# A change to a kernel

A Trainium2 kernel in raw Bass. Each change is traced through the code before it is run; then its result is given, and at the end why.

## The inputs

From the reference program:

~~~python
kernel_name = 'mk_gnn_resnorm_d4_gnn_r32_69cb88'
~~~

The reference program's inputs, by name, type and shape:

~~~text
x: float32 [3125, 128]
src: int32 [103125]
dst: int32 [103125]
edge_weight: float32 [103125]
L0_gnn_weight: float32 [128, 128]
L0_gnn_b: float32 [128]
L1_gnn_W: float32 [128, 128]
L1_gnn_att_src: float32 [4, 32]
L1_gnn_att_dst: float32 [4, 32]
L1_gnn_gat_bias: float32 [128]
L1_gnn_skip_W: float32 [128, 128]
L1_gnn_skip_b: float32 [128]
L1_gnn_ln_g: float32 [128]
L1_gnn_ln_b: float32 [128]
L2_gnn_Wq: float32 [128, 128]
L2_gnn_Wk: float32 [128, 128]
L2_gnn_Wv: float32 [128, 128]
L2_gnn_Wo: float32 [128, 128]
L3_gnn_w1_l: float32 [128, 256]
L3_gnn_w1_r: float32 [128, 256]
L3_gnn_b1: float32 [256]
L3_gnn_w2_l: float32 [256, 128]
L3_gnn_w2_r: float32 [256, 128]
L3_gnn_b2: float32 [128]
~~~

## The kernel

This version passes the check below. Parts that the changes do not touch are left out, as marked.

~~~python
from contextlib import ExitStack
import concourse.bass as bass
from concourse import mybir
F32 = mybir.dt.float32
BF16 = mybir.dt.bfloat16
I32 = mybir.dt.int32
I16 = mybir.dt.int16
ALU = mybir.AluOpType
ACT = mybir.ActivationFunctionType
AX_X = mybir.AxisListType.X
P = 128
N = 3125
D = 128
E = 103125
NT = -(-N // P)
NP = NT * P
REST = N - (NT - 1) * P
BANK = 512
CW = 400
NCW = NP // CW
HALF = NP // 2
HB = NCW // 2
UN = 5
HEADS = 4
PAIR = 64
C = D // HEADS
NCH = -(-E // P)
ECT = -(-NCH // P)
# ... lines 29 to 33 left out
SL = NP // HI
KEYS = WD * HI
LW = 8
LAPS = 4 * (NP // (4 * WD * LW))
# ... lines 38 to 43 left out
UNROLL = 4
EARLY = 2
# ... lines 46 to 106 left out
def edge_tables(nc, k):
    with ExitStack() as ctx:
        def sb(name, shape, dt=F32):
            return ctx.enter_context(nc.sbuf_tensor(name, shape, dt))
        def sem(name):
            return ctx.enter_context(nc.semaphore(name))
        BT = WT // BATCHES
        BW = BT * P
# ... lines 115 to 118 left out
        pair = sb("pair", [P, ECT, P, 2])
# ... lines 120 to 140 left out
        own = sb("own", [P, WT, 2 * P])
# ... lines 142 to 145 left out
        end = sb("end", [P, WT])
        crowd = sb("crowd", [P, WT])
        first = sb("first", [P, WT])
        more = sb("more", [P, WT])
        past = sb("past", [P, WT])
        before = sb("before", [P, WT])
        nought = sb("nought", [P, 2 * (NP - ROWS) * NP // P])
        ps = ctx.enter_context(nc.psum_tensor("ps_tab", [P, 8, BANK], F32))
# ... lines 154 to 169 left out
        def _(sp):
# ... lines 171 to 184 left out
            sp.dma_start(k.X[0:REST, NT - 1, :], k.x[(NT - 1) * P:N, :]).then_inc(x_in, 16)
# ... lines 186 to 189 left out
            sp.dma_start(k.pairs_d[0:2 * WHOLE * P].rearrange("(t p e) -> p t e", p=P, e=2 * P),
                         pair[:, 0:ECT - 1].rearrange("p t e v -> p t (e v)")).then_inc(pair_out, 16)
            sp.dma_start(k.pairs_d[2 * WHOLE * P:2 * NCH * P].rearrange("(p e) -> p e", e=2 * P),
                         pair[0:NCH - WHOLE, ECT - 1].rearrange("p e v -> p (e v)")).then_inc(pair_out, 16)
# ... lines 194 to 196 left out
        def _(pool):
# ... lines 198 to 205 left out
            pool.memset(k.ident[:, :], 0.0).then_inc(consts, 1)
# ... lines 207 to 242 left out
        def _(dve):
            count = [0]
            def step(ins):
                count[0] += 1
                ins.then_inc(dve_done, 1)
                dve.wait_ge(dve_done, count[0])
# ... lines 249 to 269 left out
            def place(b):
# ... lines 271 to 278 left out
                dve.tensor_scalar(held_i[:, ts], held[:, ts], 2.0, None, ALU.mult).then_inc(starts_ready, 1)
# ... lines 280 to 285 left out
            def unpack_near(b):
                cols = slice(b * BW, (b + 1) * BW)
# ... lines 288 to 313 left out
        def _(pe):
# ... lines 315 to 331 left out
            def turn_own(b):
                pe.wait_ge(k.own_in[b], 16 * BT)
                for i, v in enumerate((1, 0)):
# ... lines 335 to 339 left out
                    last.then_inc(turned, 1)
# ... lines 341 to 364 left out
        def _(act):
# ... lines 366 to 373 left out
            act.activation(pair[:, :, :, 1], ew[:], ACT.Copy).then_inc(ew_ready, 1)
            for v, column in ((0, k.col_ids), (1, k.col_weight)):
                act.wait_ge(cols_turned, v + 1)
                act.activation(column[:, 0:4 * P], ps[:, 2 + 2 * v, :], ACT.Copy).then_inc(cols_taken, 1)
                act.activation(column[:, 4 * P:ECOL], ps[:, 3 + 2 * v, 0:ECOL - 4 * P], ACT.Copy).then_inc(cols_taken, 1)
# ... lines 379 to 382 left out
            for b in range(BATCHES):
                cols = slice(b * BW, (b + 1) * BW)
                if b == BATCHES - 1:
                    flat_out(1, k.first)
                act.wait_ge(turned, 2 * b + 1)
                act.activation(k.near[:, b * (BW // LW):(b + 1) * (BW // LW), 2, :],
                               ps[:, 7, 0:BW].rearrange("p (a l) -> p a l", l=LW), ACT.Copy)
                act.activation(weight[:, cols], ps[:, 7, 0:BW], ACT.Copy).then_inc(taken, 1)
                act.wait_ge(turned, 2 * b + 2)
                act.activation(ids[:, cols], ps[:, 6, 0:BW], ACT.Copy).then_inc(taken, 1)
            flat_out(2, k.before)
def build_matrices(nc, k):
    with ExitStack() as ctx:
        def sb(name, shape, dt=F32):
            return ctx.enter_context(nc.sbuf_tensor(name, shape, dt))
        def sem(name):
            return ctx.enter_context(nc.semaphore(name))
# ... lines 400 to 406 left out
        ps = ctx.enter_context(nc.psum_tensor("bm_ps", [P, 8, BANK], F32))
        cols_step, reloaded = sem("bm_cols_step"), sem("bm_reloaded")
        used, lows, made, copied, redo_step, redo_made, redo_used, redo_copied, redo_stored = map(
            sem, ("bm_used", "bm_lows", "bm_made", "bm_copied", "bm_redo_step", "bm_redo_made", "bm_redo_used",
                  "bm_redo_copied", "bm_redo_stored"))
        stored = [[sem(f"bm_stored{s}{h}") for h in range(2)] for s in range(2)]
        block = ctx.enter_context(nc.Block())
        WHY = "the tables' ranges lie inside the columns"
        BANKS = 4
        PER_BANK = LW // BANKS
        HALF_BANKS = BANKS // 2
        HALF_LW = LW // 2
        WIDE = 2 * SL
        MOST = LAPS * LW * NCH
        PIECES = (LAPS // UNROLL - 1) // EARLY
# ... lines 422 to 447 left out
        def _(dve):
            dve.sem_inc(redo_used, 1)
            def onehots(lap, u, nth):
# ... lines 451 to 461 left out
                dve.tensor_tensor(planes(2, PARTS)[:, :, 0:KEYS], key.to_broadcast([P, PARTS, LW // 2, 2 * KEYS]),
                                  near(2, PARTS)[:, :, 0:KEYS], ALU.mult).then_inc(made, 1)
# ... lines 464 to 521 left out
        def _(act):
# ... lines 523 to 527 left out
            def copy_out(lap, u, nth):
                act.wait_ge(used, lap + (RING + 1))
                for h in range(2):
                    bank = BANKS * u + HALF_BANKS * h
                    act.wait_ge(stored[u][h], nth * 16 + 16)
                    act.activation(stage[:, u, HALF_LW * h:HALF_LW * (h + 1)].rearrange("p (b w) v c -> p b (w v c)", b=HALF_BANKS),
                                   ps[0:KEYS, bank:bank + HALF_BANKS, 0:PER_BANK * WIDE], ACT.Copy).then_inc(copied, 1)
# ... lines 535 to 547 left out
            def reload_early():
                for t in range(EARLY):
                    act.wait_ge(k.early_in[t], PIECES * 16)
                    load_rows(act, k.pair[:, t, :], k.weight_rs, t).then_inc(reloaded, 16)
# ... lines 552 to 558 left out
        def _(sp):
# ... lines 560 to 565 left out
            def load_early(t, n):
                sp.dma_start(k.pair[:, t, bass.ds(n * PIECE, PIECE)].rearrange("p (t h l) -> p t h l", t=1, l=SL),
                             k.weight_rs[:, t:t + 1, bass.ds(n * (HI // PIECES), HI // PIECES)]).then_inc(k.early_in[t], 16)
# ... lines 569 to 577 left out
def tile_columns(t, width=D, per_bank=4):
    return t // per_bank, (t % per_bank) * width
def flat(ps, columns=NP):
# ... lines 581 to 583 left out
def hold(eng, sem, value, held):
    eng.wait_ge(sem, value)
    eng.sem_inc(held, 1)
class Chain:
    def __init__(self, eng, sem):
        self.eng, self.sem, self.n = eng, sem, 0
    def step(self, ins):
        self.n += 1
        ins.then_inc(self.sem, 1)
        self.eng.wait_ge(self.sem, self.n)
# ... lines 594 to 601 left out
def gcn_gat_rows(nc, k, heads, cols, e, count):
    with ExitStack() as ctx:
        def sb(name, shape, dt=F32):
            return ctx.enter_context(nc.sbuf_tensor(name, shape, dt))
        def sem(name):
            return ctx.enter_context(nc.semaphore(name))
        TWO = 2
        WIDE = TWO * P
        SUPERS = -(-NT // TWO)
        LAST = SUPERS - 1
        RINGS = 6
        BLOCKS = 2
        PIECES = -(-NT // BLOCKS)
        CUT = RINGS * BLOCKS
        ROWS = PAIR + C + 1
        FLOOR = -1.0e29
        WIDTH = D + 4 * HEADS
        GROUPS = ((0, 12), (12, 20), (20, 25))
        PLACES = (((0, 0, 3), (1, 3, 3), (2, 6, 3), (3, 9, 3)), ((4, 12, 3), (5, 15, 3), (6, 18, 2)),
                  ((7, 20, 3), (3, 23, 2)))
# ... lines 622 to 627 stand in the diff
        closed = sb("gr_closed", [P, TWO, NP], BF16)
        big = sb("gr_big", [P, 1])
        src_rows = sb("gr_src_rows", [P, HEADS, NP])
        count_t = sb("gr_count_t", [P, NT, WIDE])
        r = sb("gr_r", [P, TWO, NP])
        wide_watt = sb("gr_wide_watt", [P, HEADS, P])
        e_flat = e[:].rearrange("p t c -> p (t c)")
# ... lines 635 to 640 stand in the diff
        mixed = e_flat[:, (UN + 2) * D:(UN + 4) * D].rearrange("p (s h c) -> p s h c", s=2, c=C)
        ring = [src_rows[:, u, :] for u in range(HEADS)] + [
            count_t[:].rearrange("p t c -> p (t c)")[:, 0:NP]]
        gcn_w = sb("gr_gcn_w", [D, D])
        gcn_bias = sb("gr_gcn_bias", [D, 1])
        mixing = sb("gr_mixing", [D, WIDTH])
        watt = sb("gr_watt", [P, 2 * HEADS])
        eps = sb("gr_eps", [P, 1])
        norm = NormBuffers(sb, "gcn")
        unread = sb("gr_unread", [P, NP], BF16)
        best_u = sb("gr_best_u", [P, TWO, TWO])
        under = sb("gr_under", [P, TWO, TWO])
        bounds_u = sb("gr_bounds_u", [P, 2, HEADS, TWO])
        out_t = sb("gr_out_t", [P, P])
# ... lines 655 to 660 stand in the diff
            sem, ("gr_weights_in", "gr_gcn_left", "gr_gcn_used", "gr_sums_by_act", "gr_sums_by_dve", "gr_layered",
                  "gr_rectified", "gr_turned_h", "gr_normed", "gr_var", "gr_root", "gr_x_ready", "gr_x_turned",
                  "gr_xt_out", "gr_headed", "gr_heads_out", "gr_watt_step", "gr_padded"))
        loaded = [sem(f"gr_loaded{j}") for j in range(TWO)]
        (set_up, looped, masked, bests, small, ranged, turned, raised, weighed, summed, drained, joined, kept, turned_n,
         taken_n, stored, held, opened, levelled,
         held_sp) = map(
            sem, ("gr_set_up", "gr_looped", "gr_masked", "gr_bests", "gr_small", "gr_ranged", "gr_turned", "gr_raised",
                  "gr_weighed", "gr_summed", "gr_drained", "gr_joined", "gr_kept", "gr_turned_n", "gr_taken_n",
                  "gr_stored", "gr_held", "gr_opened", "gr_levelled", "gr_held_sp"))
        node_stored = [sem(f"gr_node_stored{i}") for i in range(TWO)]
        nodes_in, next_in = sem("gr_nodes_in"), sem("gr_next_in")
        block = ctx.enter_context(nc.Block())
        counts_out = k.count_sr.rearrange("(b p) c -> p b c", p=P)
        both = k.ident[0:ROWS, :].rearrange("p (q c) -> p q c", c=PAIR)[:, :, 0:C + 1]
        def need(eng, what, value):
            if not isinstance(value, int) or value > 0:
                eng.wait_ge(what, value)
        def is_super(g, which):
# ... lines 680 to 692 stand in the diff
            work(0)
            with eng.Fori(1, LAST - 1) as g:
# ... lines 695 to 704 stand in the diff
            if h < TWO:
                return g, h + TWO
            return (None if is_super(g, LAST) else g + 1), h - TWO
        def counts_done(g):
            return g * 5 + (2 * width(g) + 1)
        @block.sync
        def _(sp):
            def load(g, j):
                load_rows(sp, count[:, j, :], k.count_rs, g * TWO + j).then_inc(loaded[j], 16)
            def store_node(g, h):
                n = TWO * (C + 1)
                hold(sp, kept, g * HEADS + (h + 1), held_sp)
                sp.dma_start(k.node_d[:, h, bass.ds(g * (TWO * (C + 1)), n)], node[:, h % TWO, 0:n]
                             ).then_inc(node_stored[h % TWO], 16)
            def super_tile(g):
                if not is_super(g, 0):
# ... lines 721 to 733 left out
                sp.dma_start(counts_out[:, :, bass.ds(g * WIDE, w)], count_t[:, :, 0:w]).then_inc(stored, 16)
# ... lines 735 to 755 left out
        def _(pool):
# ... lines 757 to 759 left out
            pool.memset(heads[:], 1.0).then_inc(set_up, 1)
            pool.memset(k.last_node[:], 1.0).then_inc(set_up, 1)
            with pool.Fori(1, NT // UN) as lap:
                for u in range(UN):
                    t = lap * UN + u
                    pool.wait_ge(gcn_used, t + (1 - UN))
                    pool.tensor_copy(left[:, u, :].unsqueeze(1), k.X[:, bass.ds(t, 1), :]).then_inc(gcn_left, 1)
            def super_tile(g):
                for j in range(width(g)):
                    pool.wait_ge(loaded[j], g * 16 + 16)
                    own = count[:, j, bass.ds((g * TWO + j) * P, P)]
                    pool.tensor_tensor(own, own, k.ident[:], ALU.add).then_inc(looped, 1)
# ... lines 772 to 780 left out
        def _(pe):
# ... lines 782 to 804 left out
            def turn_h(j):
                pe.wait_ge(rectified, min(NCW, -(-BANK * (j + 1) // CW)))
                for t in range(PER_BANK * j, min(NT, PER_BANK * (j + 1))):
                    last = pe.transpose(ps[:, j, t % PER_BANK * P:(t % PER_BANK + 1) * P], HT[:, t * P:(t + 1) * P],
                                        k.ident[:])
                last.then_inc(turned_h, 1)
            def turn_x(n):
                pe.wait_ge(x_ready, n + 1)
                for t in range(*GROUPS[n]):
                    b, c = tile_columns(t)
                    last = pe.transpose(ps[:, b, c:c + P], k.X[:, t, :], k.ident[:])
                last.then_inc(x_turned, 1)
            def mix(n):
                pe.wait_ge(xt_out, n + 1)
                for b, first, tiles in PLACES[n]:
                    if first == PLACES[2][1][1]:
                        pe.wait_ge(heads_out, 1)
                    for i in range(tiles):
                        last = pe.matmul(ps[:, b, i * WIDTH:(i + 1) * WIDTH], XT[:, (first + i) * P:(first + i + 1) * P],
                                         mixing[:], start=True, stop=True)
# ... lines 825 to 847 stand in the diff
                for j in range(width(g)):
                    for s in range(blocks):
                        bank = 0 if part == 2 else 3 * j + s // 4
                        c = j * P if part == 2 else s % 4 * P
                        last = pe.transpose(ps[:, bank, c:c + P], count[:, j, (first + s) * P:(first + s + 1) * P],
                                            k.ident[:])
                    if part < 2:
                        last.then_inc(turned_n, 1)
                if part == 2:
                    last.then_inc(turned_n, 1)
            def first_counts(g):
                pe.wait_ge(looped, g * TWO + width(g))
                need(pe, raised, g * (HEADS * PIECES))
                turn_counts(g, 0)
            def other_counts(g):
                pe.wait_ge(raised, g * (HEADS * PIECES) + PIECES)
                turn_counts(g, 1)
            def last_counts(g):
# ... lines 866 to 874 stand in the diff
                u = g * HEADS + h
                pe.wait_ge(weighed, u * 2 + 1)
                need(pe, drained, u)
                for s in range(CUT):
                    gather(g, h, s)
            def gather_chunk(g, h, i):
                if i == RINGS:
                    pe.wait_ge(weighed, (g * HEADS + h) * 2 + 2)
                for s in range(i * BLOCKS, min(NT, (i + 1) * BLOCKS)):
                    last = gather(g, h, s)
                if i == PIECES - 1:
                    last.then_inc(summed, 1)
            def join(g, h):
                u = g * HEADS + h
                pe.wait_ge(drained, u + 1)
                need(pe, kept, u)
                pe.matmul(ps[:, 6, 0:TWO * (C + 1)], out_t[0:ROWS, :], both, start=True, stop=True
                          ).then_inc(joined, 1)
            def super_tile(g):
                for h in range(HEADS):
                    g0, h0 = (g, h - 1) if h else (g - 1, HEADS - 1)
                    before = h > 0 or not is_super(g, 0)
                    for i in range(RINGS):
                        turn_piece(g, h, i)
                    for i in range(RINGS, PIECES):
                        if before:
                            gather_chunk(g0, h0, i)
# ... lines 902 to 907 stand in the diff
                        join(g0, h0)
                    if h == 0:
                        last_counts(g)
                    gather_first(g, h)
            def gather_last(h, first, end):
                u = LAST * HEADS + h
                if first == 0:
# ... lines 915 to 922 stand in the diff
                    last = pe.matmul(ps[0:REST, last_bank(h), 0:C + 1], e[:, s, places(LAST, h)], heads[:, h, s, :],
# ... lines 924 to 948 stand in the diff
                else:
                    pe.wait_ge(rows_kept, rows_parts(h - 1) + n + 1)
                first, end = GROUPS[n]
                for t in range(first, end, PER_BANK):
                    b, c = tile_columns(t)
                    w = min(end - t, PER_BANK) * P
                    last = pe.matmul(ps[:, b, c:c + w], wide_watt[:, h, :], XT[:, t * P:t * P + w], start=True, stop=True)
                last.then_inc(rows_made, 1)
            def early_counts(j):
                pe.wait_ge(looped, j + 1)
                pe.wait_ge(normed, ADDED[j])
                for bank, banks, s in EARLY_BANKS[j]:
                    for i in range(banks * PER_BANK):
                        c = i % PER_BANK * P
                        last = pe.transpose(ps[:, bank + i // PER_BANK, c:c + P], count[:, j, (s + i) * P:(s + i + 1) * P],
                                            k.ident[:])
                last.then_inc(turned_n, 1)
# ... lines 966 to 987 left out
            pe.wait_ge(taken_n, 1)
# ... lines 989 to 991 left out
            pe.wait_ge(taken_n, TWO)
# ... lines 993 to 1015 left out
        @block.scalar
        def _(act):
            def mask(g, j):
                act.wait_ge(looped, g * TWO + (j + 1))
                need(act, bests, g * (2 * HEADS) - (1 - j))
# ... lines 1021 to 1030 stand in the diff
                    need(act, stored, g * 16)
                    need(act, weighed, g * (2 * HEADS) - 1)
                else:
                    need(act, weighed, g * (2 * HEADS))
                w = width(g)
                for j in range(w if part < 2 else 1):
                    act.wait_ge(turned_n, g * 5 + (part * w + j + 1))
                    if part < 2:
                        act.activation(count_t[:, part * CUT:(part + 1) * CUT, j * P:(j + 1) * P],
                                       ps[:, 3 * j:3 * j + 3, :].rearrange("p b (s c) -> p (b s) c", c=P), ACT.Copy
                                       ).then_inc(taken_n, 1)
                    else:
                        act.activation(count_t[:, 2 * CUT, 0:w * P], ps[:, 0, 0:w * P], ACT.Copy).then_inc(taken_n, 1)
            def drain(g, h):
                act.wait_ge(summed, g * HEADS + (h + 1))
                act.activation(out_t[:], ps[:, 7, 0:P], ACT.Copy).then_inc(drained, 1)
            def keep(g, h):
                act.wait_ge(joined, g * HEADS + (h + 1))
                need(act, node_stored[h % TWO], (g * TWO + h // TWO) * 16)
                act.activation(node[:, h % TWO, :], ps[:, 6, 0:TWO * (C + 1)], ACT.Copy).then_inc(kept, 1)
            def keep_last(h):
                act.wait_ge(summed, LAST * HEADS + (h + 1))
                act.activation(k.last_node[0:REST, h, :], ps[0:REST, last_bank(h), 0:C + 1], ACT.Copy).then_inc(kept, 1)
            def super_tile(g):
                for h in range(HEADS):
                    g0, h0 = (g, h - 1) if h else (g - 1, HEADS - 1)
                    before = h > 0 or not is_super(g, 0)
                    for i in range(PIECES):
                        power(g, h, i)
                    if before:
                        drain(g0, h0)
                    if h == 0:
                        take_counts(g, 1)
                        take_counts(g, 2)
                    if is_super(g, 0):
                        if h == 1:
                            mask(1, 0)
                        if h == 2:
                            mask(1, 1)
                    elif h == 1:
                        for j in range(width(g + 1)):
                            mask(g + 1, j)
                    if h == HEADS - 1:
# ... lines 1074 to 1092 stand in the diff
                act.activation(src_rows[:, h, cut], flat(ps)[:, cut], ACT.Copy).then_inc(rows_kept, 1)
            def take_early(j):
                act.wait_ge(turned_n, j + 1)
                for bank, banks, s in EARLY_BANKS[j]:
                    last = act.activation(count_t[:, s:s + banks * PER_BANK, j * P:(j + 1) * P],
                                          ps[:, bank:bank + banks, :].rearrange("p b (s c) -> p (b s) c", c=P), ACT.Copy)
                last.then_inc(taken_n, 1)
            def keep_turned(h, half):
                cut = slice(TURNED[half][0] * P, TURNED[half][1] * P)
                act.wait_ge(rows_made, rows_parts(h) + half + 1)
                act.activation(src_rows[:, h, cut], flat(ps)[:, cut], ACT.Copy, scale=4.0).then_inc(rows_kept, 1)
            def take_sums(piece):
                cut = slice(2 * piece * CW, 2 * (piece + 1) * CW)
                act.activation(agg[:, cut].rearrange("p (b c) -> p b c", c=CW), ps[:, 2 * piece:2 * piece + 2, 0:CW],
                               ACT.Copy).then_inc(sums_by_act, 1)
# ... lines 1108 to 1112 left out
            def take_x(n):
                first, end = GROUPS[n]
                act.wait_ge(x_turned, n + 1)
                act.activation(XT[:, first * P:end * P], flat(ps)[:, first * P:end * P], ACT.Copy).then_inc(xt_out, 1)
# ... lines 1117 to 1139 left out
            for b in range(NCW):
                act.wait_ge(layered, b + 1)
                act.activation(HT[:, b * CW:(b + 1) * CW], ps[:, b, 0:CW], ACT.Relu, bias=gcn_bias[:]).then_inc(rectified, 1)
# ... lines 1143 to 1167 left out
        def _(dve):
# ... lines 1169 to 1172 left out
            def add_x(n):
                first, end = GROUPS[n]
                dve.wait_ge(turned_h, -(-end // PER_BANK))
# ... lines 1176 to 1199 left out
            def best(g, h, j):
# ... lines 1201 to 1203 left out
                done = g * (2 * HEADS) + (width(g) * h + j)
# ... lines 1205 to 1210 left out
            def level(g, pair):
                w = width(g)
                hs = slice(TWO * pair, TWO * pair + TWO)
                at = bass.ds(g * TWO, w)
                minus_d = cols[:, HEADS + TWO * pair:HEADS + TWO * pair + TWO, at]
                shifts = cols[:, 2 * HEADS:4 * HEADS, at].rearrange("p (k h) s -> p k h s", k=2)[:, :, hs]
                bound = under[:, :, 0:w]
                done = (g * TWO + pair) * 2
                if is_super(g, 0) and pair == 0:
                    dve.wait_ge(heads_out, len(GROUPS))
                dve.wait_ge(bests, g * (2 * HEADS) + (TWO * w * pair + TWO * w))
                dve.scalar_tensor_tensor(bound, best_u[:, :, 0:w], -1.25, minus_d, ALU.mult, ALU.add).then_inc(small, 1)
                dve.wait_ge(small, done + 1)
                dve.scalar_tensor_tensor(bound, bound, 0.2, bound, ALU.mult, ALU.min).then_inc(small, 1)
# ... lines 1225 to 1239 stand in the diff
                part = e[:, first:last, places(g, h)]
                dve.scalar_tensor_tensor(part, part, 1.0, count_t[:, first:last, places(g, 0)], ALU.min, ALU.mult
                                         ).then_inc(weighed, 1)
            def weigh_first(g, h):
                dve.wait_ge(raised, (g * HEADS + h) * PIECES + RINGS)
                if h == 0:
                    dve.wait_ge(taken_n, g * 5 + width(g))
                weigh(g, h, 0, CUT)
            def weigh_rest(g, h):
                dve.wait_ge(raised, (g * HEADS + h) * PIECES + PIECES)
# ... lines 1250 to 1255 stand in the diff
                    own = count[:, j, (g * TWO + j) * P:(g * TWO + j + 1) * P]
                    dve.tensor_tensor(own, own, k.ident[:], ALU.add).then_inc(looped, 1)
            def first_super():
                for h in range(TWO):
                    for j in range(TWO):
                        best(0, h, j)
                level(0, 0)
                span(0, 0)
# ... lines 1264 to 1266 left out
                weigh_first(0, 0)
                span(0, 1)
                weigh_rest(0, 0)
# ... lines 1270 to 1320 left out
            add_x(2)
            scale(1)
            measure(2)
            scale(2)
            dve.wait_ge(padded, 1)
            first_super()
# ... lines 1327 to 1353 stand in the diff
            return ctx.enter_context(nc.sbuf_tensor(name, shape, dt))
        def sem(name):
            return ctx.enter_context(nc.semaphore(name))
        RING = 4
        PIECES = ((4, 0, 4), (5, 4, 4), (6, 8, 4), (4, 12, 4), (5, 16, 4), (6, 20, 4), (4, 24, 1))
        NPIECE = len(PIECES)
        FREE_AT = (0, 0, 0, 1, 2, 3, 4)
        LAPS = NT // RING - 1
# ... lines 1362 to 1365 left out
        PER_BANK = BANK // D
        VALUES = -(-NT // PER_BANK)
# ... lines 1368 to 1395 left out
        ps = ctx.enter_context(nc.psum_tensor("ar_ps", [P, 8, BANK], F32))
        loaded = [sem(f"ar_loaded{u}") for u in range(RING)]
        (big_set, left_ready, masked, scored, bounds, bounded, raised, weighed, turned, taken, summed, kept,
         held) = map(sem, ("ar_big_set", "ar_left_ready", "ar_masked", "ar_scored", "ar_bounds", "ar_bounded",
                           "ar_raised", "ar_weighed", "ar_turned", "ar_taken", "ar_summed", "ar_kept", "ar_held"))
        (w_turned, w_out, joined, joint_out, old_turned, old_out, projected, chain, nodes_used, x_b_used, var_ready,
         root_ready, mean_ready, centred, x_ready, x_turned, xt_out, query_made, query_out) = map(
            sem, ("ar_w_turned", "ar_w_out", "ar_joined", "ar_joint_out", "ar_old_turned", "ar_old_out", "ar_projected",
                  "ar_chain", "ar_nodes_used", "ar_x_b_used", "ar_var", "ar_root", "ar_mean", "ar_centred", "ar_x_ready",
                  "ar_x_turned", "ar_xt_out", "ar_query_made", "ar_query_out"))
        xt_last = sem("ar_xt_last")
        (values_made, values_out, mixed_step, last_by_dve, last_by_act, deg_ready, deg_turned, deg_copied, deg_stored,
         head_opened) = map(
            sem, ("ar_values_made", "ar_values_out", "ar_mixed_step", "ar_last_by_dve", "ar_last_by_act", "ar_deg_ready", "ar_deg_turned",
                  "ar_deg_copied", "ar_deg_stored", "ar_head_opened"))
        block = ctx.enter_context(nc.Block())
        def each_tile_of(eng, step, first=0):
# ... lines 1413 to 1420 left out
        def _(sp):
# ... lines 1422 to 1429 left out
            with sp.Fori(0, LAPS) as lap:
                for u in range(RING):
                    t = lap * RING + u
                    sp.wait_ge(weighed, t * 2 + (2 * RING + 2))
                    load(t + RING, u)
            for t in range(LAPS * RING, NT - RING):
                sp.wait_ge(weighed, t * 2 + (2 * RING + 2))
                load(t + RING, t % RING)
            load_sources(sp, k, ring[0], 0).then_inc(ring_in[0], 16)
            for u in range(1, UN):
                sp.wait_ge(weighed, (NT - UN + u) * 2 + (2 * RING + 2))
# ... lines 1441 to 1445 left out
        def _(pool):
# ... lines 1447 to 1458 left out
            pool.tensor_tensor(ring[0][:, 0:P], ring[0][:, 0:P], k.ident[:], ALU.subtract).then_inc(head_opened, 1)
# ... lines 1460 to 1462 left out
        def _(pe):
            pe.sem_inc(scored, 2 * RING)
            pe.sem_inc(turned, 2 * NPIECE)
# ... lines 1466 to 1494 left out
            def score(t, u, s):
                pe.wait_ge(left_ready, t + 1)
                pe.wait_ge(bounds, t * 2 + (s + 2))
                for b in range(HB):
                    cols = slice(s * HALF + b * CW, s * HALF + (b + 1) * CW)
                    last = pe.matmul(ps[:, b, 0:CW], left[:, u % RING, :], k.XT[:, cols], start=True, stop=True)
                last.then_inc(scored, 1)
            def turn_piece(t, u, i):
                bank, first, n = PIECES[i]
                halves = 1 if (first + n) * P <= HALF else 2
                pe.wait_ge(weighed, t * 2 + (2 * RING + halves))
                pe.wait_ge(taken, t * NPIECE + (NPIECE + FREE_AT[i]))
                for j in range(n):
                    last = pe.transpose(ps[:, bank, j * P:(j + 1) * P],
                                        p[:, u % 2, (first + j) * P:(first + j + 1) * P], k.ident[:])
                last.then_inc(turned, 1)
            def gather(t, i):
                bank, first, n = PIECES[i]
                pe.wait_ge(taken, t * NPIECE + (NPIECE + i + 1))
                if i == 0:
                    pe.wait_ge(kept, t + 1)
# ... lines 1516 to 1562 left out
            pe.wait_ge(kept, NT + 1)
            pe.wait_ge(deg_ready, 2)
            pe.transpose(ps[0:NT, 7, 0:P], deg[:], k.ident[:])
            pe.transpose(ps[0:1, 7, P:2 * P], most[:], k.ident[:]).then_inc(deg_turned, 1)
# ... lines 1567 to 1577 left out
        def _(act):
            act.sem_inc(taken, NPIECE)
            def mask(t, u, lap):
# ... lines 1581 to 1583 left out
                act.activation(closed[:, u % 2], counts[u], ACT.Relu, scale=-BIG, bias=big[:]).then_inc(masked, 1)
            def raise_halves(t, u):
                act.wait_ge(bounded, t + 1)
                for s in range(2):
                    half = p[:, u % 2, s * HALF:(s + 1) * HALF]
                    act.activation(half, half, ACT.Exp, scale=-1.0, bias=low[:, u % 2]).then_inc(raised, 1)
            def take(t, i):
                bank, first, n = PIECES[i]
                act.wait_ge(turned, t * NPIECE + (2 * NPIECE + i + 1))
                act.activation(pt[:, i, 0:n * P], ps[:, bank, 0:n * P], ACT.Copy).then_inc(taken, 1)
# ... lines 1594 to 1602 left out
            def take_turned(n, turned_by, out, before=0):
                first, end = (ENDS if before else GROUPS)[n]
                act.wait_ge(turned_by, before + n + 1)
                act.activation(k.XT[:, first * P:end * P], flat(ps)[:, first * P:end * P], ACT.Copy).then_inc(out, 1)
# ... lines 1607 to 1611 left out
            def normalise_tiles(layer, n, first, end, dst, ready):
                act.wait_ge(mean_ready, layer * len(GROUPS) + n + 1)
                for t in range(first, end):
                    last = act.activation(dst[:, t], T[:, t], ACT.Identity, scale=norm.root[:, t:t + 1],
                                          bias=norm.mean[:, t:t + 1])
                last.then_inc(ready, 1)
            def take_query(b):
                act.wait_ge(query_made, b + 1)
                act.activation(QN[:, b * CW:(b + 1) * CW], ps[:, CHUNK_BANK[b], 0:CW], ACT.Copy).then_inc(query_out, 1)
            def take_values(j):
                first, end = j * PER_BANK, min(NT, (j + 1) * PER_BANK)
                act.wait_ge(values_made, j + 1)
                act.activation(values[:, first:end].rearrange("p t d -> p (t d)"), ps[:, 4 + j % 4, 0:(end - first) * D],
                               ACT.Copy).then_inc(values_out, 1)
# ... lines 1626 to 1628 left out
            act.activation(turned_w[:].rearrange("p n d -> p (n d)"), ps[:, 7, 0:3 * D], ACT.Copy).then_inc(w_out, 1)
# ... lines 1630 to 1633 left out
            act.activation(joint[:, 1], ps[:, 7, D:2 * D], ACT.Copy, scale=0.5).then_inc(joint_out, 1)
# ... lines 1635 to 1655 left out
            act.activation(norm.root[:], norm.var[:], ACT.Sqrt, scale=1.0 / D, bias=eps[:, 1:2]).then_inc(root_ready, 1)
            act.wait_ge(mean_ready, 2 * NG + 1)
            for first, end in ((SHARE, ENDS[1][1]), ENDS[2]):
                for t in range(first, end):
                    last = act.activation(k.X[:, t], mixed[:, t], ACT.Identity, scale=norm.root[:, t:t + 1],
                                          bias=norm.mean[:, t:t + 1])
# ... lines 1662 to 1665 left out
        def _(dve):
            dve.sem_inc(bounds, 2)
            dve.sem_inc(weighed, 2 * RING)
            dve.sem_inc(kept, 1)
# ... lines 1670 to 1746 left out
            def weigh(t, u, s):
                dve.wait_ge(raised, t * 2 + (s + 1))
                half = slice(s * HALF, (s + 1) * HALF)
                dve.tensor_tensor_reduce(out=p[:, u % 2, half], in0=p[:, u % 2, half], in1=counts[u % RING][:, half],
                                         scale=1.0, scalar=0.0, op0=ALU.mult, op1=ALU.add,
                                         accum_out=z_u[:, u % 2, s:s + 1]).then_inc(weighed, 1)
            def keep(t, u):
                dve.wait_ge(weighed, t * 2 + (2 * RING + 2))
                dve.tensor_scalar(z[:, 0:1], z_u[:, u % 2, 0:1], z_u[:, u % 2, 1:2], 1e-30, ALU.add, ALU.max
                                  ).then_inc(mixed_step, 1)
                dve.wait_ge(mixed_step, t * 3 + 1)
                dve.reciprocal(z[:, 1:2], z[:, 0:1]).then_inc(mixed_step, 1)
                dve.wait_ge(mixed_step, t * 3 + 2)
                dve.wait_ge(summed, t + 1)
                own = mixed[:, bass.ds(t, 1), :]
                dve.scalar_tensor_tensor(own, ps[:, 7, 0:D].unsqueeze(1), z[:, 1:2], k.X[:, bass.ds(t, 1), :], ALU.mult,
                                         ALU.add).then_inc(kept, 1)
                dve.wait_ge(kept, t + 2)
                dve.bn_stats(norm.s6[:, bass.ds(t, 1), :].rearrange("p t c -> p (t c)"),
                             own.rearrange("p t d -> p (t d)")).then_inc(mixed_step, 1)
# ... lines 1767 to 1837 left out
def sage_rows(nc, k, ring, ring_in, left, parts, counts_head):
    with ExitStack() as ctx:
        def sb(name, shape, dt=F32):
            return ctx.enter_context(nc.sbuf_tensor(name, shape, dt))
        def sem(name):
            return ctx.enter_context(nc.semaphore(name))
        LAPS = NT // UN
        STEPS = 2 * PARTS - 1
        PER_BANK = BANK // D
# ... lines 1847 to 1866 left out
        ps = ctx.enter_context(nc.psum_tensor("sage_ps", [P, 8, BANK], F32))
# ... lines 1868 to 2106 left out
        def _(act):
# ... lines 2108 to 2134 left out
            def write_rows(n, first, end):
                act.wait_ge(mean_ready, n + 1)
                for t in range(first, end):
                    last = act.activation(T[:, t], tiles_of(ps)[:, t], ACT.Identity, scale=norm.root[:, t:t + 1],
                                          bias=norm.mean[:, t:t + 1])
# ... lines 2140 to 2155 left out
def program(nc, ins, out):
# ... lines 2157 to 2169 left out
    with ExitStack() as ctx:
# ... lines 2171 to 2173 left out
        k.ident = sb("ident", [P, P])
# ... lines 2175 to 2177 left out
        pair = k.pair = sb("count_pair", [P, 2, NP])
# ... lines 2179 to 2202 left out
        with (nc.sbuf_tensor("heads", [P, HEADS, NT, C + 1], F32) as heads,
              nc.sbuf_tensor("att_cols", [P, 4 * HEADS, NT], F32) as cols,
              nc.sbuf_tensor("exponentials", [P, NT, 2 * P], F32) as e):
# ... lines 2206 to 2235 left out
~~~

## The check

Each version is built for the chip and then run in the instruction-level simulator with its race detector on. The run must end, and the outputs must be finite and agree with the reference within bounds. A version can fail by a data race, a semaphore race, a deadlock, NaN or inf, wrong values, a read of memory that it has not written, or a refusal by the build. The simulator fills memory that was never written with NaN and refuses most reads of bytes that still belong to an earlier tile.

## Change 1, to the kernel above

~~~diff
--- before.py
+++ after.py
@@ -622,6 +622,8 @@
         TURNED = ((0, 12), (12, 25))
         BY_PRODUCT = 2
         ADDED = (2, 6)
+        LAST_BANKS = ((4, 2, 0), (0, 1, 8))
+        LEVEL_BANKS = (3, 2)
         EARLY_BANKS = (((0, 3, 0),), ((3, 2, 0), (7, 1, 8)))
         PER_BANK = BANK // P
         TURNS = NT // PER_BANK + 1
@@ -635,6 +637,8 @@
         XT = e_flat[:, 0:NP]
         HT = e_flat[:, NP:2 * NP]
         agg = r[:, 0, :]
+        logits = r[:].rearrange("p j c -> p (j c)")[:, 0:HEADS * NT * REST].rearrange(
+            "p (h s c) -> p h s c", h=HEADS, s=NT)
         T = r[:, 1, :].rearrange("p (t d) -> p t d", d=D)
         left = e_flat[:, 0:UN * D].rearrange("p (u d) -> p u d", d=D)
         att = e_flat[:, UN * D:(UN + 2) * D].rearrange("p (s h c) -> p s h c", s=2, c=C)
@@ -655,6 +659,7 @@
         node = sb("gr_node", [P, TWO, TWO * (C + 1)])
         ps = ctx.enter_context(nc.psum_tensor("gr_ps", [P, 8, BANK], F32))
         spread, rows_made, rows_kept = map(sem, ("gr_spread", "gr_rows_made", "gr_rows_kept"))
+        level_turned, sloped = sem("gr_level_turned"), sem("gr_sloped")
         gcn_in = [sem(f"gr_gcn_in{u}") for u in range(UN)]
         (weights_in, gcn_left, gcn_used, sums_by_act, sums_by_dve, layered, rectified, turned_h, normed, var_ready,
          root_ready, x_ready, x_turned, xt_out, headed, heads_out, watt_step, padded) = map(
@@ -680,13 +685,9 @@
             return isinstance(g, int) and g == which
         def width(g):
             return 1 if is_super(g, LAST) else TWO
-        def slot(g, h):
-            return h % TWO if is_super(g, LAST) else 0
         def places(g, h):
-            first = slot(g, h) * P
+            first = h * PAIR if is_super(g, LAST) else 0
             return slice(first, first + (REST if is_super(g, LAST) else WIDE))
-        def rows(g):
-            return REST if is_super(g, LAST) else P
         def columns(g):
             return NP if is_super(g, LAST) else N
         def each_super(eng, work, last):
@@ -695,10 +696,11 @@
                 work(g)
             work(LAST - 1)
             last()
-        def ring_bank(g, h, i):
-            return (h * PIECES + i if is_super(g, LAST) else i) % RINGS
         def last_bank(h):
-            return 7 - h % TWO
+            return 7 - h
+        def level_rows(h, which):
+            first = (which * TWO + h % TWO) * REST
+            return slice(first, first + REST)
         def rows_parts(h):
             return 3 * min(h, BY_PRODUCT) + 2 * max(h - BY_PRODUCT, 0)
         def next_best(g, h):
@@ -825,23 +827,19 @@
                 last.then_inc(headed, 1)
             def turn_piece(g, h, i):
                 u = g * HEADS + h
-                chained = is_super(g, LAST) and h > 0
                 if i == 0:
                     pe.wait_ge(ranged, u + 1)
-                    if not chained:
-                        need(pe, raised, u * PIECES)
+                    need(pe, raised, u * PIECES)
                     if h == 0:
                         pe.wait_ge(taken_n, g * 5 + width(g))
                     if h == 1:
                         pe.wait_ge(taken_n, counts_done(g))
-                if i >= RINGS or chained:
+                if i >= RINGS:
                     pe.wait_ge(raised, u * PIECES + (i - RINGS + 1))
-                n = rows(g)
                 for s in range(i * BLOCKS, min(NT, (i + 1) * BLOCKS)):
-                    for j in range(width(g)):
+                    for j in range(TWO):
                         c = s % BLOCKS * WIDE + j * P
-                        last = pe.transpose(ps[:, ring_bank(g, h, i), c:c + n], r[0:n, slot(g, h) + j, s * P:(s + 1) * P],
-                                            k.ident[0:n, 0:n])
+                        last = pe.transpose(ps[:, i % RINGS, c:c + P], r[:, j, s * P:(s + 1) * P], k.ident[:])
                 last.then_inc(turned, 1)
             def turn_counts(g, part):
                 first, blocks = ((0, CUT), (CUT, CUT), (2 * CUT, 1))[part]
@@ -866,9 +864,9 @@
                 pe.wait_ge(taken_n, g * 5 + (width(g) + 1))
                 turn_counts(g, 2)
             def gather(g, h, s):
-                for j in range(width(g)):
-                    c = (slot(g, h) + j) * P
-                    last = pe.matmul(ps[j * PAIR:j * PAIR + C + 1, 7, 0:rows(g)], heads[:, h, s, :], e[:, s, c:c + rows(g)],
+                for j in range(TWO):
+                    c = j * P
+                    last = pe.matmul(ps[j * PAIR:j * PAIR + C + 1, 7, 0:P], heads[:, h, s, :], e[:, s, c:c + P],
                                      start=s == 0, stop=s == NT - 1, skip_group_check=True)
                 return last
             def gather_first(g, h):
@@ -902,6 +900,8 @@
                         turn_piece(g, h, i)
                     if h == HEADS - 1:
                         first_counts(g + 1)
+                        if is_super(g, LAST - 1):
+                            turn_level(0)
                     if h == 0:
                         other_counts(g)
                     if before:
@@ -915,8 +915,10 @@
                     pe.wait_ge(weighed, u * 2 + 1)
                     if h == 0:
                         pe.wait_ge(drained, u)
-                    else:
-                        pe.wait_ge(kept, u + 1 - TWO)
+                    if h == 1:
+                        pe.wait_ge(kept, LAST * HEADS)
+                    if h == TWO:
+                        pe.wait_ge(taken_n, counts_done(LAST))
                 if first <= CUT < end:
                     pe.wait_ge(weighed, u * 2 + 2)
                 for s in range(first, end):
@@ -924,25 +926,33 @@
                                      start=s == 0, stop=s == NT - 1, skip_group_check=True)
                 if end == NT:
                     last.then_inc(summed, 1)
+            def turn_level(pair):
+                pe.wait_ge(levelled, LAST * TWO + (pair + 1))
+                for h in range(TWO * pair, TWO * pair + TWO):
+                    for which in range(2):
+                        last = pe.transpose(ps[:, LEVEL_BANKS[pair], level_rows(h, which)],
+                                            bounds_u[0:REST, which, h, 0:1].to_broadcast([REST, P]),
+                                            k.ident[0:REST, 0:REST])
+                last.then_inc(level_turned, 1)
+            def turn_last_counts():
+                for bank, banks, s in LAST_BANKS:
+                    if bank == 0:
+                        pe.wait_ge(taken_n, LAST * 5 + 1)
+                    for i in range(banks * PER_BANK):
+                        c = i % PER_BANK * P
+                        b = CUT + s + i
+                        last = pe.transpose(ps[:, bank + i // PER_BANK, c:c + P], count[:, 0, b * P:(b + 1) * P], k.ident[:])
+                last.then_inc(turned_n, 1)
+                pe.transpose(ps[:, 1, 0:P], count[:, 0, 2 * CUT * P:NT * P], k.ident[:]).then_inc(turned_n, 1)
             def last_super():
-                g = LAST
-                for i in range(RINGS):
-                    turn_piece(g, 0, i)
+                turn_last_counts()
                 for i in range(RINGS, PIECES):
-                    gather_chunk(g - 1, HEADS - 1, i)
-                    turn_piece(g, 0, i)
-                other_counts(g)
-                join(g - 1, HEADS - 1)
-                last_counts(g)
-                for h in range(1, HEADS):
-                    for i in range(RINGS):
-                        turn_piece(g, h, i)
-                    gather_last(h - 1, 0, CUT)
-                    gather_last(h - 1, CUT, NT)
-                    for i in range(RINGS, PIECES):
-                        turn_piece(g, h, i)
-                gather_last(HEADS - 1, 0, CUT)
-                gather_last(HEADS - 1, CUT, NT)
+                    gather_chunk(LAST - 1, HEADS - 1, i)
+                join(LAST - 1, HEADS - 1)
+                turn_level(1)
+                for h in range(HEADS):
+                    gather_last(h, 0, CUT)
+                    gather_last(h, CUT, NT)
             def source_rows(h, n):
                 if h == 0:
                     pe.wait_ge(xt_out, n + 1)
@@ -1021,10 +1031,10 @@
                 act.activation(closed[:, j], count[:, j], ACT.Relu, scale=-BIG, bias=big[:]).then_inc(masked, 1)
             def power(g, h, i):
                 act.wait_ge(turned, (g * HEADS + h) * PIECES + (i + 1))
-                w = width(g) * rows(g)
                 for s in range(i * BLOCKS, min(NT, (i + 1) * BLOCKS)):
                     c = s % BLOCKS * WIDE
-                    last = act.activation(e[:, s, places(g, h)], ps[:, ring_bank(g, h, i), c:c + w], ACT.Exp, bias=cols[:, h, s:s + 1])
+                    last = act.activation(e[:, s, places(g, h)], ps[:, i % RINGS, c:c + WIDE], ACT.Exp,
+                                          bias=cols[:, h, s:s + 1])
                 last.then_inc(raised, 1)
             def take_counts(g, part):
                 if part == 0:
@@ -1074,19 +1084,31 @@
                         take_counts(g + 1, 0)
                     if before:
                         keep(g0, h0)
+            def take_last_counts():
+                act.wait_ge(turned_n, LAST * 5 + 2)
+                act.wait_ge(weighed, LAST * 2 * HEADS)
+                for bank, banks, s in LAST_BANKS:
+                    first = CUT + s
+                    last = act.activation(count_t[:, first:first + banks * PER_BANK, 0:P],
+                                          ps[:, bank:bank + banks, :].rearrange("p b (s c) -> p (b s) c", c=P), ACT.Copy)
+                last.then_inc(taken_n, 1)
+                act.wait_ge(turned_n, counts_done(LAST))
+                act.activation(count_t[:, 2 * CUT, 0:P], ps[:, 1, 0:P], ACT.Copy).then_inc(taken_n, 1)
+            def power_last(h):
+                act.wait_ge(ranged, LAST * HEADS + (h + 1))
+                for first, end in ((0, CUT), (CUT, NT)):
+                    for s in range(first, end):
+                        last = act.activation(e[:, s, places(LAST, h)], logits[:, h, s, :], ACT.Exp, bias=cols[:, h, s:s + 1])
+                    last.then_inc(raised, 1)
             def last_super():
-                g = LAST
-                for i in range(PIECES):
-                    power(g, 0, i)
-                drain(g - 1, HEADS - 1)
-                take_counts(g, 1)
-                take_counts(g, 2)
-                keep(g - 1, HEADS - 1)
+                take_last_counts()
+                drain(LAST - 1, HEADS - 1)
+                power_last(0)
+                keep(LAST - 1, HEADS - 1)
                 for h in range(1, HEADS):
-                    for i in range(PIECES):
-                        power(g, h, i)
-                    keep_last(h - 1)
-                keep_last(HEADS - 1)
+                    power_last(h)
+                for h in range(HEADS):
+                    keep_last(h)
             def keep_rows(h, n):
                 cut = slice(GROUPS[n][0] * P, GROUPS[n][1] * P)
                 act.wait_ge(rows_made, rows_parts(h) + n + 1)
@@ -1225,15 +1247,13 @@
                 dve.wait_ge(small, done + 2)
                 dve.tensor_tensor(bounds_u[:, :, hs, 0:w], bound.unsqueeze(1).to_broadcast([P, 2, TWO, w]), shifts, ALU.add
                                   ).then_inc(levelled, 1)
-            def slot_free(g, h):
-                return 1 if is_super(g, LAST) and h else 0
             def span(g, h):
                 u = g * HEADS + h
-                need(dve, turned, (u - slot_free(g, h)) * PIECES)
+                need(dve, turned, u * PIECES)
                 dve.wait_ge(levelled, g * TWO + (h // TWO + 1))
                 n = columns(g)
-                for j in range(width(g)):
-                    last = dve.tensor_scalar(r[:, slot(g, h) + j, 0:n], src_rows[:, h, 0:n], bounds_u[:, 1, h, j:j + 1],
+                for j in range(TWO):
+                    last = dve.tensor_scalar(r[:, j, 0:n], src_rows[:, h, 0:n], bounds_u[:, 1, h, j:j + 1],
                                              bounds_u[:, 0, h, j:j + 1], ALU.add, ALU.max)
                 last.then_inc(ranged, 1)
             def weigh(g, h, first, last):
@@ -1250,6 +1270,23 @@
                 if h == 0:
                     dve.wait_ge(taken_n, counts_done(g))
                 weigh(g, h, CUT, NT)
+            def slope(h):
+                out = logits[:, h]
+                own, floor_row = (ps[:, LEVEL_BANKS[h // TWO], level_rows(h, which)].unsqueeze(1).to_broadcast([P, NT, REST])
+                                  for which in (1, 0))
+                dve.wait_ge(level_turned, h // TWO + 1)
+                dve.scalar_tensor_tensor(out, cols[:, h, :].unsqueeze(2).to_broadcast([P, NT, REST]), 4.0, own, ALU.mult,
+                                         ALU.add).then_inc(sloped, 1)
+                dve.wait_ge(sloped, h + 1)
+                dve.tensor_tensor(out, out, floor_row, ALU.max).then_inc(ranged, 1)
+            def weigh_last(h):
+                done = LAST * HEADS * PIECES + 2 * h
+                dve.wait_ge(raised, done + 1)
+                if h == 0:
+                    dve.wait_ge(taken_n, counts_done(LAST))
+                weigh(LAST, h, 0, CUT)
+                dve.wait_ge(raised, done + 2)
+                weigh(LAST, h, CUT, NT)
             def add_own(g):
                 for j in range(TWO):
                     dve.wait_ge(loaded[j], g * 16 + 16)
@@ -1327,27 +1364,24 @@
             with dve.Fori(1, LAST - 1) as g:
                 super_tile(g)
             super_tile(LAST - 1)
-            span(LAST, 0)
             weigh_rest(LAST - 1, HEADS - 1)
+            slope(0)
             best(LAST, 2, 0)
-            span(LAST, 1)
-            weigh_first(LAST, 0)
+            slope(1)
             best(LAST, 3, 0)
             level(LAST, 1)
-            span(LAST, 2)
-            weigh_rest(LAST, 0)
-            weigh_first(LAST, 1)
-            weigh_rest(LAST, 1)
-            span(LAST, 3)
+            slope(2)
+            weigh_last(0)
+            weigh_last(1)
+            slope(3)
+            weigh_last(2)
             dve.wait_ge(next_in, 9 * 16)
             dve.tensor_tensor(k.vecs[:, 0], k.vecs[:, 0], k.vecs[:, 1], ALU.add)
             dve.wait_ge(turned_n, counts_done(LAST))
             dve.wait_ge(masked, LAST * TWO + 1)
             dve.tensor_tensor(count[:, 0].rearrange("p (t d) -> p t d", d=D), k.X[:],
                               k.vecs[:, 3].unsqueeze(1).to_broadcast([P, NT, D]), ALU.add)
-            for h in range(2, HEADS):
-                weigh_first(LAST, h)
-                weigh_rest(LAST, h)
+            weigh_last(HEADS - 1)
 def attend_rows(nc, k, deg, ring, ring_in, left_head, parts_head, counts_head):
     with ExitStack() as ctx:
         def sb(name, shape, dt=F32):
~~~

### Trace

1. The hunks in order:
   - Constants LAST_BANKS and LEVEL_BANKS.
   - View `logits` over `r`; semaphores level_turned and sloped.
   - `slot`, `rows` and `ring_bank` go; `places` for LAST becomes h*64; `last_bank` = 7-h; `level_rows` is new.
   - PE `turn_piece` and `gather` lose their LAST cases. `turn_level(0)` enters super_tile(LAST-1). `gather_last` gets new waits. `turn_last_counts` is new and `last_super` is rewritten.
   - ACT gets `take_last_counts` and `power_last`.
   - DVE gets `slope` and `weigh_last`; the tail is reordered.

2. Sizes. REST = 3125-3072 = 53, LAST = 12, PIECES = 13, CUT = 12. `logits` takes 4*25*53 = 5300 of the 6400 floats in r. `places(12,3)` is 192:245, inside 256. `level_rows` ends at 3*53+53 = 212 of 512 columns. Everything lies in existing buffers, so SBUF does not grow.

3. Does the new arithmetic match the old? The old span gave max(src_rows + bounds_u[1], bounds_u[0]), transposed, then Exp with bias cols[:, h, s]. The new generator runs `for which in (1, 0)`: own is bounds_u[1] and floor_row is bounds_u[0]. `turn_level` transposes bounds_u[0:53] broadcast to [53,128] against ident[0:53,0:53], giving [128,53] with the target's value in every row. in0 is cols*4. `keep_turned` copies with `scale=4.0`, which agrees with that factor for heads 2 and 3. For heads 0 and 1 the weights are left out. The bias is already cols, and the factor 4 is the slope ratio 0.8/0.2 that goes with the `0.2` in level. Shapes [P,25,53] agree on all operands. Formula agrees as far as printed.

4. Operands. Each slope instruction has one PSUM input (own or floor_row) and one SBUF input, as the Trainium skill's PSUM page requires of VectorE. The second reads out after `dve.wait_ge(sloped, h + 1)`, which closes the same-engine read-after-write. Output is SBUF fp32. The transpose is fp32 into fp32 PSUM.

5. Is r free when slope(0) writes it? The wait on `turned` that the old span(LAST, 0) held is gone. DVE now first runs weigh_rest(11,3), waiting raised >= 47*13+13 = 624. ACT's 624th raised follows its wait on turned 624, which PE's last transpose of r increments. The chain PE, ACT, DVE orders the reads of r before slope(0). The reordering carries the dependency.

6. Bank 3 at turn_level(0). Ring pieces 3 and 9 used it; first_counts(12), just before on PE, waits raised >= 12*52 = 624, so ACT's reads have ended. first_counts(12) itself has width 1 and fills banks 0, 1 and 2 only. DVE reads bank 3 after level_turned 1. No overlap.

7. Can turn_level(0) stall the rest? It waits levelled >= 25, from level(12,0) on DVE. The body of DVE super_tile is left out; the old span(LAST,0) directly after it waited for the same value, so level(12,0) is inside it. Behind the stalled PE stand join(11,2) and gather_first(11,3). The printed DVE waits are raised, taken_n, bests, small, levelled and turned; all PE pieces of (11,3) precede turn_level(0). ACT power(11,3,i), drain(11,2) and take_counts(12,0) come before keep(11,2), the one that needs join. looped 25 was already met by first_counts. No cycle on printed lines.

8. turn_last_counts. Banks 4 and 5 take blocks 12..19 and were free from raised 624. Bank 0 takes 20..23 after `taken_n >= 61`, when ACT has read banks 0..2. Bank 1 gets block 24 under the same wait. turned_n becomes 62, then 63. ACT waits 62, weighed 96, then counts_done(12) = 60+3 = 63; taken_n reaches 62 and 63. Targets count_t[12:20], [20:24] and [24] are right. weighed 96 is the end of weigh_rest(11,3), the last reader of old count_t; take_counts(12,0) on the same ACT queue already waited stored 192.

9. Deadlock in the last super. ACT takes counts, then drain(11,3) needs summed 48; PE gather chunks need weighed 96, before slope(0) on DVE. join needs drained 48 and kept 47, met by keep(11,2). PE then waits levelled 26: DVE does slope(0), slope(1) on level_turned 1, best(12,3,0), level(12,1). The printed waits of that path do not need turn_level(1). slope(2) waits level_turned 2. Bank 2 was released by taken_n 61, which PE waited. bounds_u for heads 2 and 3 are different bytes from those turn_level(0) reads.

10. e as written by power_last(0). PE's gather of (11,3) reads all 256 columns. ACT order is drain(11,3), waiting summed 48, then power_last(0), so the reads are finished. Later heads write 64:117, 128:181 and 192:245, disjoint from earlier heads.

11. Counts of raised and weighed. power_last(h) raises 2: 625, 626 for h=0, up to 632 for h=3. weigh_last(h) waits 624+2h+1 and +2. slope(h) raises ranged to 49+h, power_last(h) waits 49+h. DVE places weigh_last(0) after slope(2); ACT needs only ranged 49, no loop. weigh_last(0) waits taken_n 63. weighed becomes 97..104, and gather_last waits (48+h)*2+1 and +2.

12. Result banks. h=0 in bank 7 waits drained 48. h=1 in bank 6 waits kept 48, given by keep(11,3) after power_last(0). h=2 in bank 5 waits taken_n 63, which also frees bank 4 for h=3. Each has its own bank, so dropping the wait on keep_last is sound, and `start=s == 0` clears no other open group. keep_last(h) waits summed 49+h. DVE reads banks 2 and 3 meanwhile, ACT 7..4 only once their groups are complete. No bank is shared at once.

13. Late overwrite of count[:, 0]. DVE still waits turned_n 63 and masked 25, after which neither PE nor ACT reads it. best(12,3) now precedes slope(2), so src_rows is idle before ranged 51. Whether a hidden line waits on turned beyond 624, or uses a removed helper, cannot be seen.

14. Weighing. The riskiest new access is slope(0) writing over r without a wait on turned; weigh_rest(11,3), `dve.wait_ge(raised, (g * HEADS + h) * PIECES + PIECES)`, closes it. Next is the PE wait for level(12,0), which no printed line turns into a cycle. The only remainder is hidden lines, so the forecast is a pass.

Verdict before the run: it passes the check (chance of passing: 80 in 100).

### Result

The version passed the check.

## Why change 1 passed

A near version failed with a data race:

~~~text
RaceCondition: Single-core race (core 0)
WRITE(gr_count_t) without proper synchronization with prior op READ(gr_count_t) which is DVE instruction #894, but this WRITE is only synchronized with DVE instructions through #893.
[cut]
~~~

From that version to this one:

~~~diff
--- before.py
+++ after.py
@@ -1087,4 +1087,5 @@
             def take_last_counts():
                 act.wait_ge(turned_n, LAST * 5 + 2)
+                act.wait_ge(weighed, LAST * 2 * HEADS)
                 for bank, banks, s in LAST_BANKS:
                     first = CUT + s
~~~

The tightest place is the reuse of `count_t` at the start of the last super tile. `weigh_rest(LAST - 1, HEADS - 1)` on DVE reads blocks 12 to 24 of `count_t`, and its `weighed` increment is the 96th. `take_last_counts` on ACT overwrites columns 0:128 of those same blocks.

The old `last_super` went through `take_counts(g, 1)`, whose else branch holds `need(act, weighed, g * (2 * HEADS))`, that is 96. The new function bypasses that branch, so it needs its own wait.

Its first wait, `act.wait_ge(turned_n, LAST * 5 + 2)`, proves that PE transposed the new counts, but PE waits for no `weighed` 96 before that. Earlier, `take_counts(LAST, 0)` brought ACT to `weighed` 95, the first half's weighing.

The near version lacks `act.wait_ge(weighed, LAST * 2 * HEADS)`. Its message puts ACT's knowledge at DVE #893 and the unordered read at #894. #894 is likely `weigh_rest(11, 3)`; the message names the buffer and ids but no source line.

The rule, from the message, is that a write must be ordered after the other engine's earlier read. 12*2*4 = 96 meets it. All three writes follow this wait on one queue, block 24's included. A chip run is not run.

The trace in hindsight. The forecast was right. Step 8 decided it: it tied "weighed 96" to the end of `weigh_rest(11,3)`, the last reader of the old `count_t`, which is exactly the edge the near version lacked. Step 14 ranked `slope(0)` over `r` as riskier; that access is closed by `raised` 624, as step 5 says. 

Steps 3, 7 and 13 rested partly on left-out lines: the weights behind the factor 4 for heads 0 and 1, the place of `level(12,0)` in the DVE body, and hidden waits or helper uses. The pass settles these for the simulator: values agree within bounds, no deadlock, and no broken hidden use.

To carry over. When a specialised tail routine replaces calls to a shared copy helper, list every wait in the helper's branches and check that the new routine waits for the last reader of the buffer it overwrites, not only for the producer of its input.
